# A change to a kernel

A Trainium2 kernel in raw Bass. Each change is traced through the code before it is run; then its result is given, and at the end why.

## The kernel

This version passes the check below. Parts that the changes do not touch are left out, as marked.

~~~python
from contextlib import ExitStack
import numpy as np
import concourse.bass as bass
from concourse import mybir
F32 = mybir.dt.float32
BF16 = mybir.dt.bfloat16
I32 = mybir.dt.int32
ALU = mybir.AluOpType
ACT = mybir.ActivationFunctionType
AX_X = mybir.AxisListType.X
P = 128
BANK = 512
PAIR = 2 * BANK
EPS = 1e-5
NORM_FLOOR = 1e-12
MASKED = -1e30
RSQRT_MAGIC = float(0x5F3759DF)
A_HEADS = 16
A_DIM = 8
A_SLOT = 32
A_PER_GROUP = P // A_SLOT
A_GROUPS = A_HEADS // A_PER_GROUP
HEADS = 16
HEAD_DIM = 64
HALF = HEAD_DIM // 2
WINDOW = 32
SIM_SCALE = 8.0
INNER = HEADS * HEAD_DIM
# ... lines 29 to 31 left out
def rotary_constants(n):
# ... lines 33 to 37 left out
    base = (half + f(0.4 * HEAD_DIM)) / f(1.4 * HEAD_DIM)
    power = (t - f(n // 2)) / f(WINDOW // 2)
    scale = np.power(base[None, :], power[:, None]).astype(f)
    cos, sin = np.cos(freqs), np.sin(freqs)
    tab_c = np.zeros((n, 2, HEAD_DIM), f)
    tab_s = np.zeros((n, 2, HEAD_DIM), f)
    for m, s in enumerate((scale, f(1.0) / scale)):
        tab_c[:, m, :HALF] = tab_c[:, m, HALF:] = cos * s
        tab_s[:, m, :HALF] = -sin * s
        tab_s[:, m, HALF:] = sin * s
    return tab_c, tab_s
def mask_constants():
    i = np.arange(P)
    ident = np.eye(P, dtype=np.float32)
    rows = np.where(i[None, :] <= i[:, None], 0.0, MASKED).astype(np.float32)
    r = (i % WINDOW)[:, None]
    k = np.arange(2 * WINDOW)[None, :]
    win = np.where((k >= r) & (k <= r + WINDOW), 0.0, MASKED).astype(np.float32)
    win0 = win.copy()
    win0[:WINDOW, :WINDOW] = MASKED
    own = (np.arange(A_HEADS * A_DIM)[None, :] // A_DIM == i[:, None] // A_DIM).astype(np.float32)
    return np.concatenate([ident, rows, rows.T, win, win0, own], axis=1)
class Once:
    def __init__(self, engine):
        self.engine, self.passed = engine, {}
    def wait_ge(self, sem, value):
        if value > self.passed.get(sem.name, 0):
            self.passed[sem.name] = value
            self.engine.wait_ge(sem, value)
class Count:
    def __init__(self):
        self.n = 0
    def up(self, by=1):
        self.n += by
        return by
SEMAPHORES = """x_in x_in1 ident_in masks_in wa_in wout_in tabs_in w0_in w1_in qk_in v_in gain0_in gain1_in ones_out
# ... lines 74 to 80 stand in the diff
    x, consts = ins["x"], ins["consts"]
    batches, seq, dim = x.shape
    layers = ins["Wqkv"].shape[0]
    tiles = seq // P
    all_tiles = batches * tiles
# ... lines 86 to 88 left out
    assert dim == P and ins["Wqkv"].shape[2] == 3 * INNER
    halves = tiles // GROUP
    n_tiles = layers * all_tiles
    n_groups = n_tiles // GROUP
    with ExitStack() as ctx:
        def sb(name, shape, dt=F32):
            return ctx.enter_context(nc.sbuf_tensor(name, shape, dt))
        S = {name: ctx.enter_context(nc.semaphore(name)) for name in SEMAPHORES}
        banks = ctx.enter_context(nc.psum_tensor("banks", [P, 4, PAIR], F32))
        ARENA = 37 * PAIR + 8
        arena = sb("arena", [P, ARENA])
# ... lines 100 to 105 left out
        ident = sb("ident", [P, P])[:, :]
        MASKS = 3 * P + 4 * WINDOW
        cst_b = sb("cst_b", [P, MASKS], BF16)
        ident_b = cst_b[:, 0:P]
        mask_rows, mask_cols = cst_b[:, P:2 * P], cst_b[:, 2 * P:3 * P]
        win_b = sb("win_b", [P, 2, 8, 2 * WINDOW], BF16)
        base_c, base_s = sb("base_c", [P, tiles, 2, HEAD_DIM]), sb("base_s", [P, tiles, 2, HEAD_DIM])
        X = sb("X", [P, all_tiles, P])
        RS = 2 * HEADS
        rs_h, rs_t, rs_g = sb("rs_h", [P, RS], I32), sb("rs_t", [P, RS]), sb("rs_g", [P, RS])
        stats = sb("stats", [P, 6])
        mean_var = sb("mean_var", [P, all_tiles, 2])
        ln_v, ln_r = sb("ln_v", [P, all_tiles]), sb("ln_r", [P, all_tiles])
        w_qkv = sb("w_qkv", [P, 3 * INNER])
        w_o = [sb(f"w_o{s}", [P, CHUNKS, P]) for s in range(2)]
        w_1 = [sb(f"w_1{s}", [P, 2 * ff]) for s in range(2)]
        w_2 = [sb(f"w_2{s}", [P, nf, P]) for s in range(2)]
        vecs = [sb(f"vecs{s}", [P, 2 + 2 * nf]) for s in range(2)]
# ... lines 124 to 130 stand in the diff
        RING = 3 * A_PER_GROUP
        a_groups = batches * A_GROUPS
        MAX_UNITS, WEIGH_UNITS = [], []
        for t in range(tiles):
# ... lines 135 to 141 left out
        units = a_groups * UNITS
        LEAD = UNITS + 8
        MAXIMA_AT, TAIL = 2, 10
        QS = [carve("A", seq // 2).bitcast(BF16) for _ in range(RING)]
        KS = [carve("A", seq // 2).bitcast(BF16) for _ in range(RING)]
# ... lines 147 to 152 left out
        m_neg = [carve("A", tiles * A_PER_GROUP).rearrange("p (t j) -> p t j", j=A_PER_GROUP) for _ in range(2)]
        M_ROWS = A_PER_GROUP * PARTS * tiles
        m_parts = [carve("A", M_ROWS // 2).bitcast(BF16).rearrange("p (j s t) -> p j s t", j=A_PER_GROUP, s=PARTS) for _ in range(2)]
        m_rows = [carve("A", P // 2).bitcast(BF16) for _ in range(2)]
        m_rest = carve("A", tiles * A_PER_GROUP).rearrange("p (j t) -> p j t", j=A_PER_GROUP)
        ones_b = carve("A", seq // 2).bitcast(BF16)
        w_rows = [carve("A", A_DIM) for _ in range(3)]
        w_out_a = carve("A", P)
        VA = carve("A", tiles * A_HEADS * A_SLOT).rearrange("p (t h d) -> p t h d", h=A_HEADS, d=A_SLOT)
        pt_ring = [carve("A", A_PER_GROUP * seq).rearrange("p (j q) -> p j q", j=A_PER_GROUP) for _ in range(2)]
# ... lines 163 to 166 left out
        cat = carve("A", all_tiles * P).rearrange("p (t d) -> p t d", d=P)
        def stack(*shape):
            flat = carve("F", int(np.prod(shape)))
            names = " ".join("abc"[:len(shape)])
            return flat.rearrange(f"p ({names}) -> p {names}", **dict(zip("abc", shape))) if len(shape) > 1 else flat
        PT = [stack(CHUNKS, P) for _ in range(2)]
        xfT = [stack(seq + 1) for b in range(batches)]
# ... lines 174 to 182 stand in the diff
        xf_n, xf_T = stack(GROUP, P), stack(GROUP * P)
        gel, uT = xf_n.rearrange("p t d -> p (t d)"), stack(nf, GROUP * P)
        YA = qk_sq.rearrange("p m (t d) -> p (m t) d", d=P)
        vw_in = [ctx.enter_context(nc.semaphore(f"vw{i}")) for i in range(3)]
        stack_in = [ctx.enter_context(nc.semaphore(f"stack{i}")) for i in range(RING)]
        rows_in = [ctx.enter_context(nc.semaphore(f"rows{i}")) for i in range(RING)]
        def of_tile(n):
            return n // all_tiles, n // tiles % batches, n % tiles
# ... lines 191 to 200 left out
        def windows_loaded(tile_count, i):
            return sum(4 * WPT - 2 * (n % tiles == 0) for n in range(i, tile_count, 3))
        last_on, pair_of, before = {}, {}, {}
        turns = Count()
        def place(use, n_pairs, *readers):
# ... lines 206 to 212 stand in the diff
        place(("a_vproj", 0), 3, "a_va", 1)
        for s in range(-LEAD, units + TAIL):
            k = s + LEAD
            if k < units:
                place(("a_sc", k), 3, "a_max", k + 1)
            g, at = divmod(k - MAXIMA_AT, UNITS)
            if at == UNITS - 1 and 0 <= g < a_groups:
                place(("a_mT", g), 3, "a_mrows", g + 1)
                if g % A_GROUPS == A_GROUPS - 3 and g // A_GROUPS + 1 < batches:
                    b = g // A_GROUPS + 1
                    place(("a_xT", b), 3, "a_xnT", b + 1)
                    for m in range(2):
                        place(("a_proj", b, m), 3, "a_rest", 2 * b + m + 1)
            if 0 <= s < units:
                place(("a_wsc", s), 3, "a_exp", s + 1)
            g, at = s // UNITS - 1, s % UNITS
            if g >= 0:
                b = g // A_GROUPS
                if at == 2 and g % A_GROUPS == A_GROUPS - 1 and b + 1 < batches:
                    place(("a_vproj", b + 1), 3, "a_va", b + 2)
                if at == 4:
# ... lines 234 to 240 stand in the diff
            if s < n_tiles and s % GROUP == 0:
                place(("xsT", s // GROUP), 4, "xs_ready", 2 * (s // GROUP) + 2)
            if 0 <= s - 7 < n_tiles:
                place(("wo", s - 7), 4, "x_attn", s - 7 + 1)
            if 0 <= s - 5 < n_tiles:
                place(("pv", s - 5), 4, "o_norm", 2 * (s - 5) + 2)
            if 0 <= s - 3 < n_tiles:
                place(("sc", s - 3), 4, "sub", s - 3 + 1)
                place(("v", s - 3), 4, "v_ready", s - 3 + 1)
            if 0 <= s - 6 < n_tiles:
                place(("oT", s - 6), 4, "ot", s - 6 + 1)
            G, k = (s - 10) // GROUP, (s - 10) % GROUP
            if s >= 10 and G < n_groups:
                if k == 0:
                    if G > 0:
                        place(("f4", G - 1), 4, "x_add", G)
                    place(("f0", G), 4, "xf_ready", 2 * G + 2)
                if k == 1:
                    place(("f1", G), 4, "xf_norm", G + 1)
                if k == 2:
                    place(("f2", G), 4, "xft", G + 1)
                if k == 3:
                    for c in range(nf):
                        place(("f3", G, c), 4, "u", nf * G + c + 1)
            if s >= 10 and G == n_groups and k == 0:
                place(("f4", G - 1), 4, "x_add", G)
            if 0 <= s - 4 < n_tiles:
                place(("pT", s - 4), 4, "pt", s - 4 + 1)
            if 0 <= s - 2 < n_tiles:
                place(("tk", s - 2), 4, "kt_ready", s - 2 + 1)
# ... lines 271 to 282 stand in the diff
                w.wait_ge(S["ident_in"], 16)
                w.wait_ge(S["x_norm"], (b + 1) * tiles)
                for t in range(tiles):
                    last = e.transpose(ps[:, P * t:P * (t + 1)], X[:, b * tiles + t, :], ident)
# ... lines 287 to 334 left out
            def a_gather(g, kt):
# ... lines 336 to 339 left out
                if kt == 0 and g:
                    w.wait_ge(S["a_acc"], g)
# ... lines 342 to 350 left out
            def a_group_out(g):
                ps = pair("a_accT", g)
                w.wait_ge(S["a_acc"], g + 1)
# ... lines 354 to 365 left out
            for s in range(-LEAD, units + TAIL):
# ... lines 367 to 370 left out
                if at == UNITS - 1 and 0 <= g < a_groups:
# ... lines 372 to 387 left out
            def shift_in(G):
                l, b, half = of_group(G)
                ps = pair("xsT", G)
                if l:
                    w.wait_ge(S["x_ff"], G - batches * halves + 1)
                for k in range(GROUP):
                    last = e.transpose(ps[:, P * k:P * (k + 1)], X[:, b * tiles + half * GROUP + k, :], ident)
                last.then_inc(S["xsT"], 1)
            def project(n):
                l, b, t = of_tile(n)
                for m in range(2):
                    ps = pair("proj", n, m)
                    w.wait_ge(S["qk_in"], 16 * (l + 1))
                    w.wait_ge(S["xs_ready"], 2 * (n // GROUP) + 2)
                    for c in range(2):
                        at = m * INNER + BANK * c
                        last = e.matmul(ps[:, BANK * c:BANK * (c + 1)], xsT[b][:, P * t:P * (t + 1)], w_qkv[:, at:at + BANK],
                                        start=True, stop=True)
                    last.then_inc(S["proj"], 1)
            def turn(n):
                for m, name in ((1, "tk"), (0, "tq")):
# ... lines 409 to 415 stand in the diff
                ps = pair("sc", n)
                for half in range(2):
                    e.matmul(ps[:, BANK * half:BANK * (half + 1)], ident_b,
                             win_b[:, int(t == 0), :, :].rearrange("p c k -> p (c k)"), start=True, stop=True)
                w.wait_ge(S["kt_ready"], n + 1)
                w.wait_ge(S["qt_ready"], n + 1)
                w.wait_ge(S["kp"], n + 1)
                for c in range(CHUNKS):
                    for half in range(2):
                        for i in range(WPT):
                            r = slice(64 * half, 64 * half + 64)
                            col = BANK * half + 2 * WINDOW * c
                            last = e.matmul(ps[WINDOW * i:WINDOW * (i + 1), col:col + 2 * WINDOW],
                                            QT[r, c, WINDOW * i:WINDOW * (i + 1)],
                                            KT[n % 2][r, c, WINDOW * i:WINDOW * (i + 2)],
# ... lines 431 to 434 left out
                w_v = w_qkv[:, 2 * INNER:3 * INNER].rearrange("p (i hp d) -> p hp i d", hp=2, d=P)
                for hp in range(2):
                    last = e.matmul(ps[:, BANK * hp:BANK * (hp + 1)], xsT[b][:, P * t:P * (t + 1)], w_v[:, hp],
                                    start=True, stop=True)
                last.then_inc(S["v_proj"], 1)
            def weights_turn(n):
                ps = pair("pT", n)
                w.wait_ge(S["ex"], n + 1)
                for c in range(CHUNKS):
                    last = e.transpose(ps[:, P * c:P * (c + 1)],
                                       PB[n % 2][:, 2 * c:2 * c + 2, :].rearrange("p h k -> p (h k)"), ident)
                last.then_inc(S["pT"], 1)
            def gather(n):
# ... lines 448 to 450 left out
                w.wait_ge(vw_in[n % 3], 16 * windows_loaded(n + 1, n % 3))
                if t == 0:
                    w.wait_ge(S["vw_first"], 2 * (n // tiles + 1))
# ... lines 454 to 539 left out
        def vector_program(e):
            w = Once(e)
            ln_step, ss_step, f_step = Count(), Count(), Count()
            def ln_rsqrt(n, sem, count):
                y, v, h, t = ln_r[:, 0:n], ln_v[:, 0:n], rs_h[:, 0:n], rs_t[:, 0:n]
                w.wait_ge(sem, count.n)
                e.tensor_scalar(h, v.bitcast(I32), 1, None, ALU.logical_shift_right).then_inc(sem, count.up())
                w.wait_ge(sem, count.n)
                e.tensor_scalar(y.bitcast(I32), h, -1.0, RSQRT_MAGIC, ALU.mult, ALU.add).then_inc(sem, count.up())
                for _ in range(3):
                    w.wait_ge(sem, count.n)
                    e.tensor_tensor(t, y, y, ALU.mult).then_inc(sem, count.up())
                    w.wait_ge(sem, count.n)
                    e.scalar_tensor_tensor(out=t, in0=t, scalar=-0.5, in1=v, op0=ALU.mult, op1=ALU.mult).then_inc(sem, count.up())
                    w.wait_ge(sem, count.n)
                    e.scalar_tensor_tensor(out=y, in0=t, scalar=1.5, in1=y, op0=ALU.add, op1=ALU.mult).then_inc(sem, count.up())
                w.wait_ge(sem, count.n)
            def norm_tiles(src, dst, n, sem, count, done):
                for i in range(n):
                    w.wait_ge(sem, count.n)
                    e.bn_stats(stats[:, :], src[:, i, :]).then_inc(sem, count.up())
                    w.wait_ge(sem, count.n)
                    e.bn_aggr(mean_var[:, i, :], stats[:, :]).then_inc(sem, count.up())
                w.wait_ge(sem, count.n)
                e.tensor_scalar(ln_v[:, 0:n], mean_var[:, 0:n, 1], EPS, None, ALU.add).then_inc(sem, count.up())
                ln_rsqrt(n, sem, count)
                for i in range(n):
                    last = e.tensor_scalar(dst[:, i, :], src[:, i, :], mean_var[:, i, 0:1], ln_r[:, i:i + 1], ALU.subtract, ALU.mult)
                    if done is None or i < n - 1:
                        last.then_inc(sem, count.up())
                if done is not None:
                    last.then_inc(done, 1)
            def a_split(b, m):
                w.wait_ge(S["a_hi"], 2 * b + m + 1)
                w.wait_ge(S["a_lo"], 2 * b + m)
                e.tensor_tensor(rest, banks[:, pair_of["a_proj", b, m], :], parts[:, 0, :], ALU.subtract).then_inc(S["a_rest"], 1)
                w.wait_ge(S["a_mid"], 2 * b + m + 1)
                e.tensor_tensor(parts[:, 2, :], rest, parts[:, 1, :], ALU.subtract).then_inc(S["a_lo"], 1)
            def a_maximum(k):
# ... lines 579 to 583 left out
                e.tensor_reduce(m_neg[g % 2][:, qt, j0:j0 + many],
                                banks[:, pair_of["a_sc", k], :].rearrange("p (j n) -> p j n", j=many)[:, :, 0:n],
                                AX_X, ALU.max, negate=True).then_inc(S["a_max"], 1)
# ... lines 587 to 599 left out
            def a_group_cat(g):
# ... lines 601 to 606 left out
                e.tensor_tensor(
                    cat[:, b * tiles:(b + 1) * tiles, :].rearrange("p t (g j d) -> p t g j d", j=A_PER_GROUP, d=A_DIM)[:, :, g % A_GROUPS],
                    psv[:, :, :, 0:A_DIM], a_sum.unsqueeze(3).to_broadcast([P, tiles, A_PER_GROUP, A_DIM]),
                    ALU.mult).then_inc(S["a_cat"], 1)
            def a_output(b):
# ... lines 612 to 615 left out
                e.tensor_tensor(ya.rearrange("p t d -> p (t d)"), banks[:, pair_of["a_out", b], :],
                                xa.rearrange("p t d -> p (t d)"), ALU.add).then_inc(S["a_y"], 1)
            for b in range(batches):
                w.wait_ge(S["x_in" if b == 0 else "x_in1"], 16)
                xb = X[:, b * tiles:(b + 1) * tiles, :]
                for i in range(tiles):
                    w.wait_ge(S["ln_step"], ln_step.n)
                    e.bn_stats(stats[:, :], xb[:, i, :]).then_inc(S["ln_step"], ln_step.up())
                    w.wait_ge(S["ln_step"], ln_step.n)
                    e.bn_aggr(mean_var[:, i, :], stats[:, :]).then_inc(S["ln_step"], ln_step.up())
                w.wait_ge(S["ln_step"], ln_step.n)
                e.tensor_scalar(ln_v[:, 0:tiles], mean_var[:, 0:tiles, 1], EPS, None, ALU.add).then_inc(S["ln_step"], ln_step.up())
                ln_rsqrt(tiles, S["ln_step"], ln_step)
                for i in range(tiles):
                    e.tensor_scalar(xb[:, i, :], xb[:, i, :], mean_var[:, i, 0:1], ln_r[:, i:i + 1], ALU.subtract,
                                    ALU.mult).then_inc(S["x_norm"], 1)
                w.wait_ge(S["x_norm"], (b + 1) * tiles)
                if b == 0:
# ... lines 634 to 636 left out
                    for m in range(2):
                        at = 3 * P + 2 * WINDOW * m
                        e.tensor_copy(win_b[:, m, :, :], cst_b[:, at:at + 2 * WINDOW].unsqueeze(1).to_broadcast([P, 8, 2 * WINDOW])
# ... lines 640 to 644 left out
            for s in range(-LEAD, units + TAIL):
# ... lines 646 to 651 left out
                if at == UNITS - 1 and 0 <= g < a_groups and g % A_GROUPS == A_GROUPS - 3 and g // A_GROUPS + 1 < batches:
# ... lines 653 to 657 left out
                        a_group_cat(g)
                    if at == 9 and g % A_GROUPS == A_GROUPS - 1:
                        a_output(g // A_GROUPS)
            w.wait_ge(S["ya_out"], 16 * batches)
# ... lines 662 to 681 stand in the diff
                w.wait_ge(S["wo"], n + 1)
                if l:
                    w.wait_ge(S["x_ff"], n // GROUP - batches * halves + 1)
                e.tensor_tensor(xt, banks[:, pair_of["wo", n], 0:P], xt, ALU.add).then_inc(S["x_attn"], 1)
            def sums(n):
                w.wait_ge(S["ex"], n + 1)
                w.wait_ge(S["o_norm"], max(0, 2 * (n - 1)))
                e.tensor_reduce(sm_t[:, :], PB[n % 2], AX_X, ALU.add).then_inc(S["sm"], 1)
                w.wait_ge(S["sm"], n + 1)
                e.reciprocal(rs_o[n % 2][:, :], sm_t[:, :]).then_inc(S["recip"], 1)
            def normalise(n):
                ps = banks[:, pair_of["pv", n], :].rearrange("p (hp f i d) -> p hp f i d", hp=2, f=2, d=HEAD_DIM)
                rs = rs_o[n % 2][:, :].rearrange("p (f i hp) -> p hp f i", f=2, hp=2)
                to = O[n % 2].rearrange("p (i hp f d) -> p hp f i d", hp=2, f=2, d=HEAD_DIM)
# ... lines 696 to 698 left out
                for hp in range(2):
                    e.tensor_tensor(to[:, hp], ps[:, hp], rs[:, hp].unsqueeze(3).to_broadcast([P, 2, CHUNKS // 2, HEAD_DIM]),
                                    ALU.mult).then_inc(S["o_norm"], 1)
            def subtract(n):
                sc = banks[:, pair_of["sc", n], :].rearrange("p (h k) -> p h k", k=2 * WINDOW)
                w.wait_ge(S["sc"], n + 1)
                w.wait_ge(S["sub"], n)
                e.tensor_reduce(mx_t[:, :], sc, AX_X, ALU.max).then_inc(S["mx"], 1)
                w.wait_ge(S["mx"], n + 1)
                w.wait_ge(S["pT"], max(0, n - 1))
                w.wait_ge(S["sm"], max(0, n - 1))
                e.tensor_tensor(PB[n % 2], sc, mx_t[:, :].unsqueeze(2).to_broadcast([P, HEADS, 2 * WINDOW]), ALU.subtract
# ... lines 711 to 730 stand in the diff
                src = banks[:, pair_of["f1", G], :].rearrange("p (t d) -> p t d", d=P)
                w.wait_ge(S["f_T"], G + 1)
                w.wait_ge(S["u"], nf * G)
                norm_tiles(src, xf_n, GROUP, S["f_step"], f_step, S["xf_norm"])
                w.wait_ge(S["xf_norm"], G + 1)
            def ff_gain(G):
# ... lines 737 to 740 left out
                e.tensor_scalar(xf_T, banks[:, pair_of["f2", G], 0:BANK], vecs[l % 2][:, 0:1], vecs[l % 2][:, 1:2],
                                ALU.mult, ALU.add).then_inc(S["xft"], 1)
            def ff_gate(G):
                l, b, half = of_group(G)
                for c, n in enumerate(ff_rows):
                    w.wait_ge(S["gel"], nf * G + c + 1)
                    w.wait_ge(S["f_out"], G)
                    e.scalar_tensor_tensor(out=uT[0:n, c, :], in0=banks[0:n, pair_of["f3", G, c], 0:BANK],
                                           scalar=vecs[l % 2][0:n, 2 + c:3 + c], in1=gel[0:n, :], op0=ALU.add,
                                           op1=ALU.mult).then_inc(S["u"], 1)
            def ff_residual(G):
# ... lines 752 to 755 left out
                e.tensor_tensor(xg, banks[:, pair_of["f4", G], 0:BANK].rearrange("p (t d) -> p t d", d=P), xg,
                                ALU.add).then_inc(S["x_add"], 1)
            def nothing(G):
                pass
            for s in range(steps):
# ... lines 761 to 767 stand in the diff
                    sums(s - 4)
                if 0 <= s - 5 < n_tiles:
                    normalise(s - 5)
                if 0 <= s - 3 < n_tiles:
                    subtract(s - 3)
                if s >= 10:
                    G, k = (s - 10) // GROUP, (s - 10) % GROUP
                    if k == 0 and G > 0:
# ... lines 776 to 783 stand in the diff
                w.wait_ge(S["x_ff"], n_groups - (all_tiles - t0) // GROUP + 1)
                e.tensor_tensor(YA[:, g, :], X[:, g, :], YA[:, g, :], ALU.add).then_inc(S["final"], 1)
        def scalar_program(e):
            w = Once(e)
            def a_copy_x(b):
# ... lines 789 to 792 left out
                e.copy(xnT, banks[:, pair_of["a_xT", b], :]).then_inc(S["a_xnT"], 1)
            def a_split(b, m):
# ... lines 795 to 798 left out
                e.copy(parts[:, 0, :], banks[:, pair_of["a_proj", b, m], :]).then_inc(S["a_hi"], 1)
                w.wait_ge(S["a_rest"], 2 * b + m + 1)
                e.copy(parts[:, 1, :], rest).then_inc(S["a_mid"], 1)
            def a_copy_v(b):
# ... lines 803 to 805 left out
                e.copy(VA[:, :, :, 0:A_DIM], banks[:, pair_of["a_vproj", b], :].rearrange("p (t h d) -> p t h d", t=tiles, d=A_DIM)
                       ).then_inc(S["a_va"], 1)
            def a_maxima_rows(g):
# ... lines 809 to 811 left out
                e.copy(m_rows[g % 2][0:M_ROWS, :], banks[0:M_ROWS, pair_of["a_mT", g], 0:P]).then_inc(S["a_mrows"], 1)
            def a_exp(s):
# ... lines 814 to 817 left out
                e.activation(pt_ring[quad % 2][:, j0:j0 + many, 0:n],
                             banks[:, pair_of["a_wsc", s], :].rearrange("p (j n) -> p j n", j=many)[:, :, 0:n], ACT.Exp,
                             scale=float(A_DIM) ** -0.5).then_inc(S["a_exp"], 1)
            def a_copy_sums(g):
                w.wait_ge(S["a_gather"], (g + 1) * tiles)
                w.wait_ge(S["a_accT"], g)
                e.copy(accT, banks[:, 3, :]).then_inc(S["a_acc"], 1)
# ... lines 825 to 828 left out
            for s in range(-LEAD, units + TAIL):
                g, at = divmod(s + LEAD - MAXIMA_AT, UNITS)
                if at == UNITS - 1 and 0 <= g < a_groups:
# ... lines 832 to 846 left out
            w.wait_ge(S["zero_xs"], batches)
            def shift_in(G):
                l, b, half = of_group(G)
                c0 = half * GROUP * P
                ps = banks[:, pair_of["xsT", G], :]
                w.wait_ge(S["xsT"], G + 1)
                w.wait_ge(S["v_proj"], max(0, GROUP * (G - 2)))
                w.wait_ge(S["proj"], max(0, 2 * GROUP * (G - 2)))
                e.copy(xsT[b][0:64, c0:c0 + GROUP * P], ps[0:64, 0:GROUP * P]).then_inc(S["xs_ready"], 1)
                e.copy(xsT[b][64:P, c0 + 1:c0 + 1 + GROUP * P], ps[64:P, 0:GROUP * P]).then_inc(S["xs_ready"], 1)
# ... lines 857 to 870 stand in the diff
                w.wait_ge(S["kp"], n)
                e.copy(KT[n % 2][:, :, WINDOW:WINDOW + P], banks[:, pair_of["tk", n], :].rearrange("p (c q) -> p c q", q=P)
                       ).then_inc(S["kt_ready"], 1)
                w.wait_ge(S["tq"], n + 1)
                w.wait_ge(S["sc"], n)
# ... lines 876 to 885 stand in the diff
            def weights(n):
                w.wait_ge(S["pT"], n + 1)
                w.wait_ge(S["pv"], max(0, n - 1))
                e.copy(PT[n % 2].rearrange("p c q -> p (c q)"), banks[:, pair_of["pT", n], :]).then_inc(S["pt"], 1)
            def outputs(n):
                w.wait_ge(S["oT"], n + 1)
                w.wait_ge(S["wo"], n)
                e.copy(OT.rearrange("p c q -> p (c q)"), banks[:, pair_of["oT", n], :]).then_inc(S["ot"], 1)
            def ff_shift(G):
                l, b, half = of_group(G)
                c0 = half * GROUP * P
                ps = banks[:, pair_of["f0", G], :]
                w.wait_ge(S["f_xT"], G + 1)
                w.wait_ge(S["zero_xf"], batches)
                w.wait_ge(S["f_T"], max(0, G - (1 if half else 2)))
                e.copy(xfT[b][0:64, c0:c0 + GROUP * P], ps[0:64, 0:GROUP * P]).then_inc(S["xf_ready"], 1)
                e.copy(xfT[b][64:P, c0 + 1:c0 + 1 + GROUP * P], ps[64:P, 0:GROUP * P]).then_inc(S["xf_ready"], 1)
            def ff_gelu(G):
                l, b, half = of_group(G)
                w.wait_ge(S[f"w{l % 2}_in"], 16 * (4 + 3 * nf + 1) * (l // 2 + 1))
                for c, n in enumerate(ff_rows):
# ... lines 907 to 909 left out
                    e.activation(gel[0:n, :], banks[0:n, pair_of["f3", G, c], BANK:PAIR], ACT.Gelu,
# ... lines 911 to 930 left out
        def gpsimd_program(e):
            w = Once(e)
            newton = Count()
# ... lines 934 to 937 left out
            w.wait_ge(S["wa_in"], 48)
            w.wait_ge(S["masks_in"], 16)
            for m in range(3):
# ... lines 941 to 959 stand in the diff
                e.memset(xsT[b][HEAD_DIM:P, 0:1], 0.0).then_inc(S["zero_xs"], 1)
                w.wait_ge(S["zero_xs"], b + 1)
# ... lines 962 to 968 stand in the diff
                    w.wait_ge(S["newton"], newton.n)
                    e.tensor_tensor(t, t, v, ALU.mult).then_inc(S["newton"], newton.up())
                    w.wait_ge(S["newton"], newton.n)
                    e.tensor_scalar(t, t, -0.5, 1.5, ALU.mult, ALU.add).then_inc(S["newton"], newton.up())
                    w.wait_ge(S["newton"], newton.n)
                    last = e.tensor_tensor(y, y, t, ALU.mult)
                    if i < 2:
                        last.then_inc(S["newton"], newton.up())
                        w.wait_ge(S["newton"], newton.n)
                last.then_inc(S["rn"], 1)
                w.wait_ge(S["rn"], n + 1)
            def rotate(n):
# ... lines 981 to 994 stand in the diff
                if t == 0:
                    e.memset(KT[n % 2][:, :, 0:WINDOW], 0.0).then_inc(S["kp"], 1)
                else:
                    w.wait_ge(S["kt_ready"], n)
# ... lines 999 to 1004 stand in the diff
            def ff_bias(G):
                l, b, half = of_group(G)
                xg = X[:, b * tiles + half * GROUP:b * tiles + (half + 1) * GROUP, :]
                w.wait_ge(S["x_add"], G + 1)
# ... lines 1009 to 1016 stand in the diff
                    ff_bias((s - 14) // GROUP)
# ... lines 1018 to 1026 stand in the diff
                s = l % 2
                done = S[f"w{s}_in"]
                if l >= 2:
                    w.wait_ge(S["f_out"], (l - 1) * batches * halves)
                    w.wait_ge(S["x_ff"], (l - 1) * batches * halves)
                e.dma_start(w_o[s][:, :, :], ins["Wo"][l].rearrange("(c p) d -> p c d", p=P)).then_inc(done, 16)
                e.dma_start(w_1[s][:, :], ins["W1"][l]).then_inc(done, 16)
                for c, n in enumerate(ff_rows):
                    e.dma_start(w_2[s][0:n, c, :], ins["W2"][l, P * c:P * c + n, :]).then_inc(done, 16)
                    for m in range(2):
                        at = m * ff + P * c
                        e.dma_start(vecs[s][0:n, 2 + m * nf + c:3 + m * nf + c],
                                    ins["b1"][l, at:at + n].rearrange("(p a) -> p a", a=1)).then_inc(done, 16)
                e.dma_start(vecs[s][:, 0:1], ins["ln_g"][l].rearrange("(p a) -> p a", a=1)).then_inc(done, 16)
                e.dma_start(vecs[s][:, 1:2], ins["ln_b"][l].rearrange("(p a) -> p a", a=1)).then_inc(done, 16)
                e.dma_start(b2_all[s][:, :], ins["b2"][l:l + 1, :].to_broadcast([P, P])).then_inc(done, 16)
            def load_qk(l):
                w.wait_ge(S["proj"], 2 * all_tiles * l)
                e.dma_start(w_qkv[:, 0:2 * INNER], ins["Wqkv"][l, :, 0:2 * INNER]).then_inc(S["qk_in"], 16)
            def load_v(l):
                w.wait_ge(S["v_proj"], all_tiles * l)
                e.dma_start(w_qkv[:, 2 * INNER:3 * INNER], ins["Wqkv"][l, :, 2 * INNER:3 * INNER]).then_inc(S["v_in"], 16)
            def load_gains(l):
                w.wait_ge(S["tab_s"], 2 * l)
                w.wait_ge(S["tab_c"], l)
                for m, name in enumerate(("q_scale", "k_scale")):
                    e.dma_start(qk_gain[:, m, :], ins[name][l:l + 1, :].to_broadcast([P, HEAD_DIM])).then_inc(S[f"gain{m}_in"], 16)
            def load_stacks(g):
                b = g // A_GROUPS
                for j in range(A_PER_GROUP):
# ... lines 1057 to 1062 left out
                    for s in range(PARTS):
                        rows = slice(ROWS // PARTS * s, ROWS // PARTS * (s + 1))
                        e.dma_start(QS[slot][rows, :], q[:, s:s + 1, :].to_broadcast([A_DIM, PARTS, seq])).then_inc(stack_in[slot], 16)
# ... lines 1066 to 1090 left out
            e.dma_start(ident, consts[:, 0:P]).then_inc(S["ident_in"], 16)
# ... lines 1092 to 1101 left out
            for tab, src in ((base_c, ins["tab_c"]), (base_s, ins["tab_s"])):
                e.dma_start(tab[:, :, :, :], src.rearrange("(t p) m d -> p t m d", p=P)).then_inc(S["tabs_in"], 16)
# ... lines 1104 to 1107 left out
            load_gains(0)
            for s in range(-LEAD, units + TAIL):
                g, at = divmod(s + LEAD - MAXIMA_AT, UNITS)
                if at == UNITS - 1 and 0 <= g < a_groups:
# ... lines 1112 to 1116 left out
                if g >= 0:
                    if at == 0 and g + 3 < a_groups:
# ... lines 1119 to 1121 left out
            def windows(n):
                l, b, t = of_tile(n)
                w.wait_ge(S["pv"], max(0, n - 2))
                w.wait_ge(S["v_ready"], n + 1)
# ... lines 1126 to 1134 stand in the diff
                            r = 64 * hp + WINDOW * (1 - prior)
                            e.dma_start(Vw[n % 3][r:r + WINDOW, i, :], src[:, BANK * hp:BANK * (hp + 1)]).then_inc(vw_in[n % 3], 16)
            w.wait_ge(S["ya_out"], 16 * batches)
            for s in range(steps):
                if s and s < n_tiles and s % all_tiles == 0:
                    load_qk(s // all_tiles)
                if s >= all_tiles and s < n_tiles and s % all_tiles == 3:
                    load_v(s // all_tiles)
                if 0 <= s - 3 < n_tiles:
                    windows(s - 3)
                if s >= 14 and (s - 14) % GROUP == 0:
# ... lines 1146 to 1153 stand in the diff
                b, first = divmod(t0, tiles)
                w.wait_ge(S["final"], t0 // GROUP + 1)
                e.dma_start(out[b, P * first:P * (first + GROUP), :].rearrange("(t p) d -> p t d", p=P), YA[:, t0:t0 + GROUP, :]
                            ).then_inc(S["out_done"], 16)
            w.wait_ge(S["out_done"], 16 * all_tiles // GROUP)
# ... lines 1159 to 1168 left out
def kernel(**inputs):
# ... lines 1170 to 1175 left out
    arrays["tab_c"], arrays["tab_s"] = rotary_constants(shape[1])
    ins = {n: nc.dram_tensor(n, a.shape, mybir.dt.from_np(a.dtype), kind="ExternalInput").ap() for n, a in arrays.items()}
# ... lines 1178 to 1184 left out
~~~

## The check

Each version is built for the chip and then run in the instruction-level simulator with its race detector on. The run must end, and the outputs must be finite and agree with the reference within bounds. A version can fail by a data race, a semaphore race, a deadlock, NaN or inf, wrong values, a read of memory that it has not written, or a refusal by the build. The simulator fills memory that was never written with NaN and refuses most reads of bytes that still belong to an earlier tile.

## Change 1, to the kernel above

~~~diff
--- before.py
+++ after.py
@@ -74,7 +74,7 @@
 parts0_out parts1_out xa_in rows_out ya_out ya_back out_done
 ln_step x_norm masks_b wdiag ones_set a_xT a_xnT a_proj a_hi a_rest a_mid a_lo a_vproj a_va va_set
 a_sc a_max a_mstep a_mlo a_mT a_mrows a_wsc a_exp a_gather a_acc a_accT a_recip a_cat a_out a_y
-tab_c tab_s zero_xs zero_xf xsT xs_ready proj raw sq ss_sum ss_step seed newton rn qn sw rc rot tk tq kt_ready qt_ready kp
+tab_c tab_s zero_xs zero_xf xsT xs_ready proj raw sq ss_sum ss_step seed newton rn rc sw rs rot tk tq kt_ready qt_ready kp
 sc mx sub v_proj v_ready vw_first ex sm recip pT pt pv o_norm oT ot wo x_attn
 f_xT xf_ready f_T f_step xf_norm f_nT xft h gel u f_out x_add x_ff final""".split()
 def build(nc, ins, out, scratch, parts_dram, rows_dram):
@@ -124,7 +124,7 @@
         b2_all = [sb(f"b2_all{s}", [P, P]) for s in range(2)]
         qk_gain = sb("qk_gain", [P, 2, HEAD_DIM])
         tab_cl, tab_sl = sb("tab_cl", [P, tiles, 2, HEAD_DIM]), sb("tab_sl", [P, tiles, 2, HEAD_DIM])
-        ss, rn = sb("ss", [P, 2 * HEADS]), sb("rn", [P, 2 * HEADS])
+        ss, rn = [[sb(f"{name}{i}", [P, 2 * HEADS]) for i in range(2)] for name in ("ss", "rn")]
         mx_t, sm_t, rs_o = sb("mx_t", [P, HEADS]), sb("sm_t", [P, HEADS]), [sb(f"rs_o{i}", [P, HEADS]) for i in range(2)]
         PARTS = 3
         ROWS = A_DIM * PARTS * PARTS
@@ -174,9 +174,9 @@
         PB, QT = [stack(HEADS, 2 * WINDOW) for _ in range(2)], stack(CHUNKS, P)
         xsT = [stack(seq + 1) for b in range(batches)]
         qk_raw = [stack(2, INNER) for _ in range(2)]
-        qk_sq, qk_sw, qk_rot = stack(2, INNER), stack(2, INNER), stack(2, INNER)
+        qk_sq, qk_sw, qk_rot = stack(2, INNER), stack(2, INNER), [stack(2, INNER) for _ in range(2)]
         KT = [stack(CHUNKS, WINDOW + P) for _ in range(2)]
-        V = [stack(INNER) for _ in range(3)]
+        V = [stack(INNER) for _ in range(2)]
         Vw = [stack(WPT, INNER // 2) for _ in range(3)]
         O = [stack(INNER) for _ in range(2)]
         OT = stack(CHUNKS, P)
@@ -206,7 +206,7 @@
             i = turns.n % n_pairs
             turns.up()
             pair_of[use], before[use] = i, last_on.get(i)
-            last_on[i] = readers
+            last_on[i] = [readers[k:k + 2] for k in range(0, len(readers), 2)]
         place(("a_xT", 0), 3, "a_xnT", 1)
         for m in range(2):
             place(("a_proj", 0, m), 3, "a_rest", m + 1)
@@ -234,7 +234,7 @@
                     place(("a_accT", g), 3, "a_cat", g + 1)
                 if at == 8 and g % A_GROUPS == A_GROUPS - 1:
                     place(("a_out", b), 3, "a_y", b + 1)
-        last_on[3] = ("a_acc", a_groups)
+        last_on[3] = [("a_acc", a_groups)]
         turns.n = 0
         steps = n_tiles + 7 + 5
         for s in range(steps):
@@ -271,12 +271,12 @@
                 place(("tq", s - 2), 4, "qt_ready", s - 2 + 1)
             if s < n_tiles:
                 for m in range(2):
-                    place(("proj", s, m), 4, "sq", 2 * s + m + 1)
+                    place(("proj", s, m), 4, "rc", 2 * s + m + 1)
         def tensor_program(e):
             w = Once(e)
             def pair(*use):
-                if before[use]:
-                    w.wait_ge(S[before[use][0]], before[use][1])
+                for done, count in before[use] or []:
+                    w.wait_ge(S[done], count)
                 return banks[:, pair_of[use], :]
             def a_project(b):
                 ps = pair("a_xT", b)
@@ -409,7 +409,7 @@
                     ps = pair(name, n)
                     w.wait_ge(S["rot"], 2 * n + 2 - m)
                     for c in range(CHUNKS):
-                        last = e.transpose(ps[:, P * c:P * (c + 1)], qk_rot[:, m, P * c:P * (c + 1)], ident)
+                        last = e.transpose(ps[:, P * c:P * (c + 1)], qk_rot[n % 2][:, m, P * c:P * (c + 1)], ident)
                     last.then_inc(S[name], 1)
             def score(n):
                 l, b, t = of_tile(n)
@@ -662,20 +662,23 @@
             w.wait_ge(S["a_y"], batches)
             def norms(n):
                 w.wait_ge(S["sq"], 2 * n + 2)
-                w.wait_ge(S["rn"], n)
-                w.wait_ge(S["rc"], 2 * n)
-                e.tensor_reduce(ss[:, :], qk_sq.rearrange("p m (h d) -> p (m h) d", d=HEAD_DIM), AX_X, ALU.add).then_inc(S["ss_sum"], 1)
+                w.wait_ge(S["rn"], max(0, n - 1))
+                w.wait_ge(S["rot"], max(0, 2 * (n - 1)))
+                v = ss[n % 2]
+                e.tensor_reduce(v[:, :], qk_sq.rearrange("p m (h d) -> p (m h) d", d=HEAD_DIM), AX_X, ALU.add).then_inc(S["ss_sum"], 1)
                 w.wait_ge(S["ss_sum"], n + 1)
-                e.tensor_scalar(ss[:, :], ss[:, :], NORM_FLOOR ** 2, None, ALU.max).then_inc(S["ss_step"], ss_step.up())
+                e.tensor_scalar(v[:, :], v[:, :], NORM_FLOOR ** 2, None, ALU.max).then_inc(S["ss_step"], ss_step.up())
                 w.wait_ge(S["ss_step"], ss_step.n)
-                e.tensor_scalar(rs_h[:, :], ss[:, :].bitcast(I32), 1, None, ALU.logical_shift_right).then_inc(S["ss_step"], ss_step.up())
+                e.tensor_scalar(rs_h[:, :], v[:, :].bitcast(I32), 1, None, ALU.logical_shift_right).then_inc(S["ss_step"], ss_step.up())
                 w.wait_ge(S["ss_step"], ss_step.n)
-                e.tensor_scalar(rn[:, :].bitcast(I32), rs_h[:, :], -1.0, RSQRT_MAGIC, ALU.mult, ALU.add).then_inc(S["seed"], 1)
-            def add(n):
+                e.tensor_scalar(rn[n % 2][:, :].bitcast(I32), rs_h[:, :], -1.0, RSQRT_MAGIC, ALU.mult, ALU.add).then_inc(S["seed"], 1)
+            def scale(n):
+                w.wait_ge(S["rn"], n + 1)
                 for m in (1, 0):
-                    w.wait_ge(S["sw"], 4 * n + 2 * m + 2)
-                    w.wait_ge(S["rc"], 2 * n + m + 1)
-                    e.tensor_tensor(qk_rot[:, m, :], qk_rot[:, m, :], qk_sw[:, m, :], ALU.add).then_inc(S["rot"], 1)
+                    w.wait_ge(S["rs"], 2 * n + 2 - m)
+                    to = qk_rot[n % 2][:, m, :].rearrange("p (h d) -> p h d", d=HEAD_DIM)
+                    e.tensor_tensor(to, to, rn[n % 2][:, HEADS * m:HEADS * (m + 1)].unsqueeze(2).to_broadcast([P, HEADS, HEAD_DIM]),
+                                    ALU.mult).then_inc(S["rot"], 1)
             def residual(n):
                 l, b, t = of_tile(n)
                 xt = X[:, b * tiles + t, :]
@@ -711,20 +714,13 @@
                                 ).then_inc(S["sub"], 1)
             def rotate(n):
                 l, b, t = of_tile(n)
-                raw = qk_raw[n % 2]
-                w.wait_ge(S["rn"], n + 1)
-                w.wait_ge(S["raw"], 2 * n + 2)
+                w.wait_ge(S["tab_c"], l + 1)
+                w.wait_ge(S["tk"], max(0, n - 1))
+                w.wait_ge(S["tq"], max(0, n - 1))
                 for m in range(2):
-                    e.tensor_tensor(raw[:, m, :].rearrange("p (h d) -> p h d", d=HEAD_DIM),
-                                    raw[:, m, :].rearrange("p (h d) -> p h d", d=HEAD_DIM),
-                                    rn[:, HEADS * m:HEADS * (m + 1)].unsqueeze(2).to_broadcast([P, HEADS, HEAD_DIM]),
-                                    ALU.mult).then_inc(S["qn"], 1)
-                for m in range(2):
-                    w.wait_ge(S["qn"], 2 * n + m + 1)
-                    w.wait_ge(S["tab_c"], l + 1)
-                    w.wait_ge(S["tq" if m == 0 else "tk"], n)
-                    e.tensor_tensor(qk_rot[:, m, :].rearrange("p (h d) -> p h d", d=HEAD_DIM),
-                                    raw[:, m, :].rearrange("p (h d) -> p h d", d=HEAD_DIM),
+                    w.wait_ge(S["raw"], 2 * n + m + 1)
+                    e.tensor_tensor(qk_rot[n % 2][:, m, :].rearrange("p (h d) -> p h d", d=HEAD_DIM),
+                                    banks[:, pair_of["proj", n, m], :].rearrange("p (h d) -> p h d", d=HEAD_DIM),
                                     tab_cl[:, t, m, :].unsqueeze(1).to_broadcast([P, HEADS, HEAD_DIM]),
                                     ALU.mult).then_inc(S["rc"], 1)
             def ff_norm(G):
@@ -761,7 +757,7 @@
                 if 0 <= s - 1 < n_tiles:
                     norms(s - 1)
                 if 0 <= s - 2 < n_tiles:
-                    add(s - 2)
+                    scale(s - 2)
                 if 0 <= s - 7 < n_tiles:
                     residual(s - 7)
                 if 0 <= s - 4 < n_tiles:
@@ -776,8 +772,8 @@
                         ff_residual(G - 1)
                     if G < n_groups:
                         (nothing, ff_norm, ff_gain, ff_gate)[k](G)
-                if 0 <= s - 1 < n_tiles:
-                    rotate(s - 1)
+                if s < n_tiles:
+                    rotate(s)
             w.wait_ge(S["ya_back"], 16)
             for t0 in range(0, all_tiles, GROUP):
                 g = slice(t0, t0 + GROUP)
@@ -857,14 +853,14 @@
             def project(n):
                 raw = qk_raw[n % 2]
                 for m in range(2):
-                    ps = banks[:, pair_of["proj", n, m], :]
                     w.wait_ge(S["proj"], 2 * n + m + 1)
                     if n >= 2:
                         w.wait_ge(S["sw"], 4 * (n - 1))
-                        w.wait_ge(S["rc"], 2 * (n - 1))
-                    e.copy(raw[:, m, :], ps).then_inc(S["raw"], 1)
-                    w.wait_ge(S["ss_sum"], n)
-                    e.activation(qk_sq[:, m, :], ps, ACT.Square).then_inc(S["sq"], 1)
+                    e.copy(raw[:, m, :], banks[:, pair_of["proj", n, m], :]).then_inc(S["raw"], 1)
+                w.wait_ge(S["ss_sum"], n)
+                for m in range(2):
+                    w.wait_ge(S["raw"], 2 * n + m + 1)
+                    e.activation(qk_sq[:, m, :], raw[:, m, :], ACT.Square).then_inc(S["sq"], 1)
             def turn(n):
                 w.wait_ge(S["tk"], n + 1)
                 w.wait_ge(S["sc"], max(0, n - 1))
@@ -876,10 +872,10 @@
                 e.copy(QT.rearrange("p c q -> p (c q)"), banks[:, pair_of["tq", n], :]).then_inc(S["qt_ready"], 1)
             def values(n):
                 w.wait_ge(S["v_proj"], n + 1)
-                if n >= 3:
-                    w.wait_ge(vw_in[n % 3], 16 * windows_loaded(n - 2, n % 3))
+                if n >= 2:
                     w.wait_ge(vw_in[(n - 2) % 3], 16 * windows_loaded(n - 1, (n - 2) % 3))
-                e.copy(V[n % 3], banks[:, pair_of["v", n], :]).then_inc(S["v_ready"], 1)
+                    w.wait_ge(vw_in[(n - 1) % 3], 16 * windows_loaded(n, (n - 1) % 3))
+                e.copy(V[n % 2], banks[:, pair_of["v", n], :]).then_inc(S["v_ready"], 1)
             def exponents(n):
                 w.wait_ge(S["sub"], n + 1)
                 e.activation(PB[n % 2], PB[n % 2], ACT.Exp, scale=SIM_SCALE).then_inc(S["ex"], 1)
@@ -941,19 +937,21 @@
                 e.tensor_tensor(w_diag[m].rearrange("p (h d) -> p h d", d=A_DIM), w_rows[m].unsqueeze(1).to_broadcast([P, A_HEADS, A_DIM]), own_head, ALU.mult
                                 ).then_inc(S["wdiag"], 1)
             e.memset(ones_b[0:PARTS, :], 1.0).then_inc(S["ones_set"], 1)
-            def load_tables(l):
+            def load_cos(l):
                 w.wait_ge(S["gain0_in"], 16 * (l + 1))
                 w.wait_ge(S["gain1_in"], 16 * (l + 1))
                 w.wait_ge(S["tabs_in"], 32)
                 w.wait_ge(S["rc"], 2 * all_tiles * l)
-                w.wait_ge(S["sw"], 4 * all_tiles * l)
                 e.tensor_tensor(tab_cl[:, :, :, :], base_c[:, :, :, :],
                                 qk_gain[:, :, :].unsqueeze(1).to_broadcast([P, tiles, 2, HEAD_DIM]), ALU.mult).then_inc(S["tab_c"], 1)
+            def load_sin(l):
+                w.wait_ge(S["sw"], 4 * all_tiles * l)
                 for d, o in ((0, HALF), (HALF, 0)):
                     e.tensor_tensor(tab_sl[:, :, :, d:d + HALF], base_s[:, :, :, d:d + HALF],
                                     qk_gain[:, :, o:o + HALF].unsqueeze(1).to_broadcast([P, tiles, 2, HALF]), ALU.mult
                                     ).then_inc(S["tab_s"], 1)
-            load_tables(0)
+            load_cos(0)
+            load_sin(0)
             w.wait_ge(S["ya_out"], 16 * batches)
             w.wait_ge(S["tab_s"], 2)
             for b in range(batches):
@@ -962,7 +960,7 @@
                 e.memset(xfT[b][HEAD_DIM:P, 0:1], 0.0).then_inc(S["zero_xf"], 1)
                 w.wait_ge(S["zero_xf"], b + 1)
             def norms(n):
-                y, v, t = rn[:, :], ss[:, :], rs_g[:, :]
+                y, v, t = rn[n % 2][:, :], ss[n % 2][:, :], rs_g[:, :]
                 w.wait_ge(S["seed"], n + 1)
                 for i in range(3):
                     e.tensor_tensor(t, y, y, ALU.mult).then_inc(S["newton"], newton.up())
@@ -981,14 +979,19 @@
                 l, b, t = of_tile(n)
                 raw = qk_raw[n % 2]
                 w.wait_ge(S["tab_s"], 2 * (l + 1))
-                w.wait_ge(S["rot"], 2 * n)
-                for m in range(2):
-                    w.wait_ge(S["qn"], 2 * n + m + 1)
+                w.wait_ge(S["rs"], 2 * n)
+                for m in (1, 0):
+                    w.wait_ge(S["raw"], 2 * n + m + 1)
                     for d, o in ((0, HALF), (HALF, 0)):
                         e.tensor_tensor(qk_sw[:, m, :].rearrange("p (h d) -> p h d", d=HEAD_DIM)[:, :, d:d + HALF],
                                         raw[:, m, :].rearrange("p (h d) -> p h d", d=HEAD_DIM)[:, :, o:o + HALF],
                                         tab_sl[:, t, m, d:d + HALF].unsqueeze(1).to_broadcast([P, HEADS, HALF]), ALU.mult
                                         ).then_inc(S["sw"], 1)
+                for m in (1, 0):
+                    w.wait_ge(S["sw"], 4 * n + 4 - 2 * m)
+                    w.wait_ge(S["rc"], 2 * n + m + 1)
+                    to = qk_rot[n % 2][:, m, :]
+                    e.tensor_tensor(to, to, qk_sw[:, m, :], ALU.add).then_inc(S["rs"], 1)
             def keys_before(n):
                 l, b, t = of_tile(n)
                 w.wait_ge(S["sc"], max(0, n - 1))
@@ -999,6 +1002,7 @@
                     e.tensor_copy(KT[n % 2][:, :, 0:WINDOW], KT[(n - 1) % 2][:, :, P:P + WINDOW]).then_inc(S["kp"], 1)
             def first_values(n):
                 w.wait_ge(S["pv"], max(0, n - 2))
+                w.wait_ge(S["rs"], 2 * min(n_tiles, n + 3))
                 for hp in range(2):
                     e.memset(Vw[n % 3][64 * hp:64 * hp + WINDOW, 0, :], 0.0).then_inc(S["vw_first"], 1)
                 w.wait_ge(S["vw_first"], 2 * (n // tiles + 1))
@@ -1009,8 +1013,12 @@
                 w.wait_ge(S[f"w{l % 2}_in"], 16 * (4 + 3 * nf + 1) * (l // 2 + 1))
                 e.tensor_tensor(xg, xg, b2_all[l % 2][:, :].unsqueeze(1).to_broadcast([P, GROUP, P]), ALU.add).then_inc(S["x_ff"], 1)
             for s in range(steps):
+                if s and s < n_tiles and s % all_tiles == 0:
+                    load_cos(s // all_tiles)
                 if 0 <= s - 1 < n_tiles:
-                    norms(s - 1)
+                    rotate(s - 1)
+                if s and s < n_tiles and s % all_tiles == 0:
+                    load_sin(s // all_tiles)
                 if 0 <= s - 3 < n_tiles and (s - 3) % tiles == 0:
                     first_values(s - 3)
                 if s >= 14 and (s - 14) % GROUP == 0 and (s - 14) // GROUP < n_groups:
@@ -1018,9 +1026,7 @@
                 if 0 <= s - 2 < n_tiles:
                     keys_before(s - 2)
                 if 0 <= s - 1 < n_tiles:
-                    rotate(s - 1)
-                if s and s < n_tiles and s % all_tiles == 0:
-                    load_tables(s // all_tiles)
+                    norms(s - 1)
         def sync_program(e):
             w = Once(e)
             def load_layer(l):
@@ -1126,9 +1132,9 @@
                 for prior in (1, 0):
                     for i in range(WPT):
                         if i >= prior:
-                            src = V[n % 3][WINDOW * (i - prior):WINDOW * (i - prior + 1), :]
+                            src = V[n % 2][WINDOW * (i - prior):WINDOW * (i - prior + 1), :]
                         elif t:
-                            src = V[(n - 1) % 3][P - WINDOW:P, :]
+                            src = V[(n - 1) % 2][P - WINDOW:P, :]
                         else:
                             continue
                         for hp in range(2):
@@ -1146,8 +1152,8 @@
                     done = (s - 14) // GROUP + 1
                     if done % (batches * halves) == 0 and done // (batches * halves) + 1 < layers:
                         load_layer(done // (batches * halves) + 1)
-                if s and s < n_tiles and s % all_tiles == 0:
-                    load_gains(s // all_tiles)
+                if s % all_tiles == 4 and s // all_tiles + 1 < layers:
+                    load_gains(s // all_tiles + 1)
             w.wait_ge(S["ss_sum"], n_tiles)
             e.dma_start(YA, scratch.rearrange("b (t p) d -> p (b t) d", p=P)).then_inc(S["ya_back"], 16)
             for t0 in range(0, all_tiles, GROUP):
~~~

### Trace

1. The hunks, in order.
- Semaphores: `qn` goes, `rs` comes.
- `ss`, `rn` and `qk_rot` become pairs; `V` drops from 3 slots to 2.
- `last_on` holds lists of pairs; `pair` loops over them; the last reader of `("proj", s, m)` changes from `sq` to `rc`.
- Tensor `turn` reads `qk_rot[n % 2]`.
- Vector: `norms` uses the pairs; `scale` replaces `add`; `rotate` reads the proj PSUM pair and runs at step s instead of s+1.
- Scalar: `project` squares `raw` from SBUF; `values` uses `V[n % 2]`.
- GpSimd: `load_tables` splits into `load_cos` and `load_sin`; `rotate` orders m as (1, 0) and adds into `qk_rot`; `first_values` waits on `rs`; the loop is reordered.
- Sync: `windows` reads `V[n % 2]`; `load_gains` moves to `s % all_tiles == 4`.

2. Arena space. `qk_rot` grows by one `stack(2, INNER)`, 2048 floats; `V` shrinks by 1024. Net growth is 1024 floats in region "F" of `ARENA = 37 * PAIR + 8` = 37896. With seq 1024, 2 batches, WPT 4, GROUP 4, CHUNKS 8: PT 2048, xfT 2050, PB 2048, QT 1024, xsT 2050, qk_raw 4096, qk_sq 2048, qk_sw 2048, qk_rot 4096, KT 2560, V 2048, Vw 6144, O 2048, OT 1024, xf_n 512, xf_T 512 give 36356, plus uT at 512·nf. With nf = 3 that is 37892 after the change, 4 below the limit; so it fits for nf ≤ 3. `carve` and nf are left out. `ss` and `rn` add 256 bytes.

3. PSUM pair `proj`. Scalar copies it after `proj >= 2n+m+1` and increments `raw`; vector reads it after `raw >= 2n+m+1`. The two readers are serial, so no bank collision arises. `rc` counts in order m = 0, 1, so `rc >= 2s+m+1` is the right release. The vector op has one PSUM input and one SBUF input, which is legal.

4. Can the `rc` release deadlock? Pair turns are modulo 4, and each steady step places wo, pv, sc, v, oT, pT, tk, tq, proj, proj at least. The proj pairs of step s are reused by the third and fourth placements of step s+1. Vector `rotate(s)` is last in vector step s and needs `raw(s)`, `tk`, `tq >= s-1` (tile s-2, step s). All are step-s work, so tensor step s+1 waiting on it forms no cycle. Early: step 0 places xsT, proj, proj; step 1 places proj(1,0) on pair 3 and proj(1,1) on pair 0; step 2's tk takes pair 1 behind `rc >= 1`, met by `rotate(0)`.

5. `qk_rot[n % 2]` chain. Vector writes after `tk`, `tq >= n-1`, so tile n-2's transposes are done, and those waited for `rot` of n-2. GpSimd adds after `rc >= 2n+m+1` and `sw >= 4n+4-2m`; for m = 1 that is 4n+2, for m = 0 4n+4, matching order (1, 0). `scale` waits `rs >= 2n+2-m`: m = 1 gives 2n+1, the first add. Tensor waits `rot >= 2n+2-m` with order (1, 0). The counts agree for n = 0 (1, 2) and n = 1 (3, 4). Scaling after rotation is linear per head, so the values are unchanged.

6. `qk_sw`, `raw`, `qk_sq`. `rs >= 2n` protects `qk_sw` from the previous adds. Scalar overwrites `raw[n % 2]` after `sw >= 4(n-1)`, all four muls of tile n-2. Its own Square of tile n-2 read `raw`; `project(n-1)` waited `ss_sum >= n-1`, which follows `sq >= 2(n-2)+2`. That closes it. `qk_sq` is rewritten after `ss_sum >= n`.

7. `ss`, `rn`, `rs_h`. Vector `norms(n)` waits `rn >= n-1` (GpSimd finished with slot n-2) and `rot >= 2(n-1)` (`scale(n-2)` finished reading `rn`). `scale(n-2)` runs at step n, `norms(n)` at step n+1, so the wait is reachable. `rs_h` is one buffer: the seed op of tile n-1 reads it, and the shift of tile n writes it. The old `rn >= n` covered this; now `rn >= n-1` covers only seed n-2. Between them, `scale(n-2)` waits `rn >= n-1` and, for each m, `rs >= 2n-2-m`. Vector `rotate(n)` waits `raw(n)` and `tk >= n-1`. `subtract(n-3)` waits `sc >= n-2`, needing `kp` of tile n-3 from GpSimd step n-1, before GpSimd `norms(n-2)`. So `sc >= n-2` does not cover it. On the vector engine itself, `ss_sum >= n+1` and `ss_step` wait on later vector instructions. The Trainium skill, page "VectorE: DVE Perf Modes", states that the next op does not start until the pipe empties, though a next op that is not held starts earlier, and its warning concerns read-after-write only. This is write-after-read, with two completed later ops in between; ordered through the in-order queue, though not by a `seed` wait.

8. `V` with two slots. `values(n)` overwrites `V[n % 2]`, read by windows n-2 and n-1. The waits name ring slots (n-2)%3 and (n-1)%3 with counts through tiles n-2 and n-1: for n = 2, slot 0 at 16·14, slot 1 at 16·16. `windows(n-1)` needs `v_ready >= n` and `pv >= n-3`; pv(n-4) is at step n+1, earlier than `values(n)` at step n+3. Sync issues it in step n+2; `load_qk` before it needs only earlier proj. Each ring semaphore carries one window batch at a time, since `windows(n+2)` waits on `v_ready >= n+3`.

9. `first_values(n)` at step n+3 follows `rotate(n+2)` on GpSimd, which brings `rs` to 2(n+3). The wait is met, and `min` handles the tail.

10. Tables and gains. `load_gains(l)` waits `tab_s >= 2l`, `tab_c >= l`; at s = 4 for l = 1 both hold from the prologue. Gain semaphores: DMA l+1 waits `tab_c >= l+1`, which follows the wait on gain l. `load_cos(l)` at s = l·all_tiles waits `rc >= 2s`, vector `rotate(s-1)` at step s-1, independent of GpSimd step s. Vector `rotate(s)` then waits `tab_c >= l+1`. `load_sin(l)` follows `rotate(s-1)` and waits `sw >= 4s`. It lacks gain waits, but `load_cos` precedes it on the same engine and holds them.

11. Shared arena start. Vector `rotate(0)` writes `qk_rot[0]` after `ya_out` and `a_y` waits; GpSimd writes follow `ya_out`. The `YA` DMA over `qk_sq` waits `ss_sum >= n_tiles`, after the last Square and reduce.

12. GpSimd order. `keys_before(s-2)` needs `kt_ready >= s-2` from step s-1 and `sc >= s-3`, tile s-4 at step s-1. Vector `scale(s-2)` needs `rs` and `rn` from GpSimd step s-1; GpSimd `norms(s-1)` needs vector `norms(s-1)`, first in step s. No cycle appears.

13. Weighing. No certain fault was found. The riskiest access is the `rs_h` rewrite, closed by `w.wait_ge(S["ss_step"], ss_step.n)` on later vector ops; the arena margin rests on nf ≤ 3. The version is expected to pass, with a reported race on `rs_h` the main alternative.

Verdict before the run: it passes the check (chance of passing: 62 in 100).

### Result

The version passed the check. It also gave the right result on a Trainium2 chip.

## Why change 1 passed

A near version failed with a data race:

~~~text
RaceCondition: Serialization hazard (Pool instruction with Q7 core 4 writing SBUF partitions 64-79 then Pool instruction with Q7 core 0 writing SBUF partitions 64-79): the earlier instruction is Pool instruction #61 and engine Pool is only synchronized with Pool instructions through #59 when the current instruction issues; two Q7 cores both reading, or both writing, the same 16 SBUF partitions at the same time can corrupt data and hang the Pool engine (seen on trn2 hardware). Make the Pool engine wait for the earlier instruction's completion before it issues the current one.
Earlier instruction:
[cut]
~~~

From that version to this one:

~~~diff
--- before.py
+++ after.py
@@ -1003,4 +1003,5 @@
             def first_values(n):
                 w.wait_ge(S["pv"], max(0, n - 2))
+                w.wait_ge(S["rs"], 2 * min(n_tiles, n + 3))
                 for hp in range(2):
                     e.memset(Vw[n % 3][64 * hp:64 * hp + WINDOW, 0, :], 0.0).then_inc(S["vw_first"], 1)
~~~

The weak point was `first_values`, whose GpSimd memsets the reordered loop now issues right behind `rotate(s - 1)`; `load_sin` stands between them in the code, but it runs only where `s % all_tiles == 0`, and `first_values` does not run in those steps. `rotate` ends with two adds, `e.tensor_tensor(to, to, qk_sw[:, m, :], ALU.add).then_inc(S["rs"], 1)`, over all 128 partitions, and GpSimd does not wait for them there. The memset starts at partition `64 * hp`.

The deciding rule comes from the near version's message: two Q7 cores must not both write the same 16 partitions at once. It speaks of partitions, not of bytes, and `Vw` and `qk_rot` are separate parts of the arena. It names core 4 and then core 0 writing partitions 64-79, with #61 unsynchronized. The pair is cut, but the code fits it: the last wait in `rotate` is on `sw` and leaves only the two adds unsynchronized, #60 and #61, and of the two memsets behind them only the `hp = 1` one starts at partition 64. On trn2 this has been seen to corrupt data and hang the engine, as the message says; the near version was not run on a chip. The Trainium skill, page "GPSIMD Engine Reference", warns that consecutive Pool instructions are no barrier between cores, but only for a read after another core's write.

`w.wait_ge(S["rs"], 2 * min(n_tiles, n + 3))` closes it: at step n+3, `rotate(n+2)` brings `rs` to 2(n+3). Before the change, `norms(s - 1)` stood in front, ending with `w.wait_ge(S["rn"], n + 1)`.

The trace in hindsight. The forecast was right. The trace missed the real risk: step 9 counted the `rs` wait correctly but tested only that it can be met, not the Q7 write hazard it prevents; step 13 ranked `rs_h` first.

Step 8 holds in its guard of the ring semaphores, though it leaves out a link: `values(n+2)` waits for batch n on `vw_in[n % 3]`, so `v_ready >= n+3` in `windows(n+2)` follows that batch, and `windows(n+3)`, which next loads the slot, comes later on the same engine. Its `pv >= n+1` is a second guard.

Step 2 rested on guessed shapes, `nf` and the left-out `carve`; step 8 placed scalar `values(n)` through a left-out loop. The pass settles the space; the `rs_h` rewrite stands in the passing version unreported.

To carry over. When a raw GpSimd loop is reordered, check each instruction that starts at a partition offset, such as a memset from partition 64, against the Pool instructions now in front of it that nothing has waited for. Where one of them writes the same partitions through another core, a wait that covers its completion or an explicit drain is needed even when the two write different bytes.
